# A change to a kernel

A Trainium2 kernel in raw Bass. Each change is traced through the code before it is run; then its result is given, and at the end why.

## The inputs

The reference program's inputs, by name, type and shape:

~~~text
x: float32 [4, 512, 256]
ctx_1024: float32 [4, 512, 256]
itok_BxS2_4_31999: int32 [4, 512]
ctxb_2048x64: float32 [4, 512, 64]
mask_1xS2_bf0: bool [1, 512]
L0_xattn_m_norm_w: float32 [256]
L0_xattn_in_proj_w: float32 [256, 1288]
L0_xattn_conv_w: float32 [768, 4]
L0_xattn_conv_b: float32 [768]
L0_xattn_dt_bias: float32 [8]
L0_xattn_A_log: float32 [8]
L0_xattn_D_skip: float32 [8]
L0_xattn_gnorm_w: float32 [512]
L0_xattn_out_proj_w: float32 [512, 256]
L0_xattn_ca_ln_w: float32 [256]
L0_xattn_ca_ln_b: float32 [256]
L0_xattn_Wq: float32 [256, 256]
L0_xattn_Wk: float32 [256, 256]
L0_xattn_Wv: float32 [256, 256]
L0_xattn_Wo: float32 [256, 256]
L1_xattn_W_q: float32 [256, 128]
L1_xattn_W_k: float32 [256, 128]
L1_xattn_W_v: float32 [256, 128]
L1_xattn_W_o: float32 [128, 256]
L1_xattn_w1: float32 [256, 256]
L1_xattn_b1: float32 [256]
L1_xattn_w2: float32 [256, 256]
L1_xattn_b2: float32 [256]
L2_xattn_q_norm_g: float32 [256]
L2_xattn_q_norm_b: float32 [256]
L2_xattn_kv_norm_g: float32 [256]
L2_xattn_kv_norm_b: float32 [256]
L2_xattn_Wq: float32 [256, 256]
L2_xattn_Wk: float32 [256, 256]
L2_xattn_Wv: float32 [256, 256]
L2_xattn_Wo: float32 [256, 256]
L2_xattn_bo: float32 [256]
L3_xattn_A: float32 [64, 64]
L3_xattn_Bmat: float32 [256, 64]
L3_xattn_Cmat: float32 [64, 256]
L3_xattn_W_in: float32 [256, 256]
L3_xattn_b_in: float32 [256]
L3_xattn_W_qkv: float32 [768, 256]
L3_xattn_b_qkv: float32 [768]
L3_xattn_W_o: float32 [256, 256]
L3_xattn_b_o: float32 [256]
L3_xattn_W_prog: float32 [256, 64]
L3_xattn_b_prog: float32 [256]
L3_xattn_g1: float32 [256]
L3_xattn_beta1: float32 [256]
L3_xattn_g2: float32 [256]
L3_xattn_beta2: float32 [256]
~~~

## The kernel

This version passes the check below. Parts that the changes do not touch are left out, as marked.

~~~python
from contextlib import ExitStack
import numpy as np
import concourse.bass as bass
from concourse import mybir
F32 = mybir.dt.float32
BF16 = mybir.dt.bfloat16
I32 = mybir.dt.int32
ALU = mybir.AluOpType
ACT = mybir.ActivationFunctionType
AX = mybir.AxisListType.X
P = 128
NB = 4
T = 512
D = 256
KD = D // P
NCH = T // P
NT = NB * NCH
# ... lines 18 to 24 left out
HM = 8
HP = DI // HM
XBC = DI + 2 * NST
XG = XBC // P
# ... lines 29 to 51 left out
QUADS = [(G, q) for G, (c, li, b) in enumerate(STAGES) for q in range(LAYERS[li].quads)]
NQ = len(QUADS)
TURN = NQ // NCH
FIRST_QUAD = [min(i for i, (g, _) in enumerate(QUADS) if g == G) for G in range(NS)]
OCTETS = [(G, w) for G, (c, li, b) in enumerate(STAGES) for w in range(LAYERS[li].quads // 2)]
OCTET_AT = {gw: o for o, gw in enumerate(OCTETS)}
# ... lines 58 to 68 left out
def pack_plan():
    sizes = [
        ("ident", P), ("neghalf", 1), ("inv512", 1),
        ("kvg2", KD), ("kvb2", KD), ("g31", KD), ("b31", KD), ("bk3", KD),
        ("mnorm", KD), ("gnorm", 4), ("convw", XG * CONV), ("convb", XG), ("dtb", HM), ("alog", HM), ("dskip", HM),
# ... lines 74 to 80 stand in the diff
        ("wq3", KD * 256), ("wo3", KD * 256), ("bq3", KD), ("bo3", 256),
        ("win3", KD * 256), ("bin3", KD), ("bmat3", KD * S3), ("g32", KD), ("b32", KD),
        ("at3", S3), ("cmat3", 256),
# ... lines 84 to 91 left out
CUTS = [0] + [PLAN[name][0] for name in ("wk0", "wv0", "inw", "wq0")] + [NPACK]
def after_steps(li):
    step = dict(rd=0, rdT=1, on=2, wo=2, add=3)
# ... lines 95 to 97 left out
    step.update(xT=tp + 1, q=tp + 1, qT=tp + 2, u_hT=tp + 2, u_u=tp + 2, u_out=tp + 3)
# ... lines 99 to 116 left out
def build(nc, x, ctx_in, probs, maskf, pack, kd, vd, out):
    with ExitStack() as stack:
        def sb(name, shape, dt=F32):
            return stack.enter_context(nc.sbuf_tensor(name, shape, dt))
        sems = {}
        def sem(name):
            if name not in sems:
                sems[name] = stack.enter_context(nc.semaphore(name))
            return sems[name]
        W = sb("W", [P, NPACK])
        def w(name, parts=None):
            a, n = PLAN[name]
            v = W[:, a:a + n]
            return v if parts is None else v.rearrange("p (k n) -> p k n", k=parts)
# ... lines 131 to 133 left out
        def wide(ap, n):
            return ap.unsqueeze(2).to_broadcast([P, ap.shape[1], n])
        RES = sb("RES", [P, NT, D])
        res_by_b = RES[:, :, :].rearrange("p (c b) d -> p c b d", b=NB)
        CX = sb("CX", [P, NT, D])
        UTraw = sb("UT", [P, (T + 1) * NB])
# ... lines 140 to 142 left out
        UT = UTraw[0:S3, :].rearrange("p (t b) -> p t b", b=NB)
# ... lines 144 to 149 left out
        negA = sb("negA", [P, HM])
# ... lines 151 to 174 left out
        xc = [a1.take(XG * T).rearrange("p (g t) -> p g t", g=XG) for _ in range(NB)]
# ... lines 176 to 184 left out
        XT = [(arena[:, 17920:18944] if b == 0 else CX[:, (b - 1) * NCH:b * NCH, :].rearrange("p a d -> p (a d)")
               ).rearrange("p (k t) -> p k t", k=KD) for b in range(NB)]
        dts = UTraw[:, 0:12 * NT * HM].rearrange("p (i a h) -> p i a h", i=12, a=NT)
        Hst = SSraw[:, :].rearrange("p (b n) -> p b n", b=NB)
        a2 = Carve(arena[:, rest:17920])
        class Room:
            def __init__(self, at, seg, i):
                self.y, self.y2, self.xdt, self.zt, self.xr, self.xw, uT = (at.take(DI) for _ in range(7))
                self.uT = uT.rearrange("p (k n) -> p k n", k=4)
                self.seg = seg.rearrange("p (h n) -> p h n", h=HM)
                self.BG = sb(f"BG{i}", [P, 2, P])
                self.st = sb(f"stm{i}", [P, 4])
# ... lines 197 to 203 stand in the diff
        Ks = [kroom.take(KD * T).rearrange("p (g t) -> p g t", g=KD) for _ in range(4)]
        Vs = [a3.take(NCH * D).rearrange("p (k n) -> p k n", k=NCH) for _ in range(4)]
# ... lines 206 to 218 left out
        ps = stack.enter_context(nc.psum_tensor("ps", [P, 8, 512], F32))
        bank = [[ps[:, 4 * s + i, :] for i in range(4)] for s in range(2)]
        psT = ps[:, 4, :]
# ... lines 222 to 227 stand in the diff
            b, at = divmod(k, NCH)
            return None if at == 0 else (b, 2 * (at - 1) + j)
        def number(bg):
            return bg[0] * XG + bg[1]
        def early_out(i):
            at = (ps[:, i // 2, :] if i < 8 else psT if i < 10 else psX[0])
            return at[:, i % 2 * D:i % 2 * D + D]
        warm = sb("warm", [P, 1])
# ... lines 236 to 250 left out
        def _(sp):
# ... lines 252 to 270 left out
            for k in range(NT):
                b, kt = divmod(k, NCH)
                sp.wait_ge(sem("c_dve"), k + 1)
# ... lines 274 to 301 left out
        def _(pool):
# ... lines 303 to 306 left out
            pool.memset(ones_b[:, :], 1.0).then_inc(sem("zeroed"), 1)
            for i in range(NF):
                ins = pool.memset(xpad[i][:, 0:CONV - 1], 0.0)
            ins.then_inc(sem("zeroed"), 1)
# ... lines 311 to 318 left out
            def sum_probs():
                pool.wait_ge(sem("pb_in"), 16)
                nc.gpsimd.tensor_tensor(pbs, pb[:, :, 0, :], pb[:, :, 1, :], ALU.add).then_inc(sem("mod_pb"), 1)
                for i in range(2, NCH):
                    pool.wait_ge(sem("mod_pb"), i - 1)
                    nc.gpsimd.tensor_tensor(pbs, pbs, pb[:, :, i, :], ALU.add).then_inc(sem("mod_pb"), 1)
            def gate_root(k):
# ... lines 326 to 329 left out
                nc.gpsimd.tensor_scalar(t[:, 1:2], t[:, 0:1], 1.0 / DI, 4.0 * EPS, ALU.mult, ALU.add).then_inc(sem("m2_ve"), 1)
# ... lines 331 to 338 left out
            for k in range(NT):
                if k + 2 < NT:
                    c_root(k + 2)
                if k % NCH == NCH - 1 and k + 1 < NT:
# ... lines 343 to 358 stand in the diff
                    norm("pre", 3, 0)
                    norm("pre", 4, 1)
# ... lines 361 to 365 left out
            pool.memset(UT[:, 0, :], 0.0).then_inc(sem("zeroed"), 1)
# ... lines 367 to 382 left out
        def _(act):
            act.wait_ge(sem("par_c"), 16)
            nc.scalar.activation(warm[:, :], col("bk3", 0), ACT.Identity)
            def ctx_ev(k):
                X, s = side[k % 2], k % 2
                act.wait_ge(sem("c_tpn"), k + 1)
# ... lines 389 to 405 left out
            def ctx_values(k):
                act.wait_ge(sem("c_proj"), 4 * k + 3)
                nc.scalar.copy(VS[k % 2][:, 0:384], side[k % 2][0][:, 0:384]).then_inc(sem("c_act"), 1)
            def keep_xT(b):
                act.wait_ge(sem("xt_tp"), 2 * b + 1)
                if b == 0:
                    act.wait_ge(sem("zeroed"), 2)
                nc.scalar.activation(XT[b][:, 0, :], item[0], ACT.Identity, scale=col("mnorm", 0)).then_inc(sem("xt_act"), 1)
            def keep_item(k, j):
# ... lines 415 to 420 left out
                g = f % XG
                nc.scalar.copy(xpad[f % NF][:, CONV - 1:], item[j])
                nc.scalar.activation(acc[f % NF], item[j], ACT.Identity, bias=col("convb", g),
                                     scale=col("convw", g * CONV + CONV - 1)).then_inc(sem("m_fa"), 1)
            def silu(k, j):
# ... lines 426 to 428 left out
                b, g = divmod(f, XG)
                act.wait_ge(sem("m_fc"), (f + 1) * (CONV - 1))
                if f == (NB - 1) * XG:
# ... lines 432 to 434 left out
            for k in range(NT):
# ... lines 436 to 438 left out
                    ctx_ev(k + 1)
                if k == 3:
# ... lines 441 to 449 stand in the diff
                    keep_item(k, 0)
                    keep_item(k, 1)
# ... lines 452 to 454 left out
                if k < NT - 1:
                    keep_item(k, 0)
# ... lines 457 to 464 stand in the diff
                    ins = nc.scalar.activation(first_xT_of[b][:, kk, :], first_bank(b)[:, kk * P:(kk + 1) * P], ACT.Identity,
                                               bias=col("lnb0", kk), scale=col("lng0", kk))
                ins.then_inc(sem("L0_xT"), 1)
            def first_qT(b):
                act.wait_ge(sem("L0_q"), b + 1)
# ... lines 470 to 476 stand in the diff
                r, X = rooms[k % 2], bank[k % 2]
                def intra_weights():
# ... lines 479 to 481 left out
                    for i in range(2):
                        ins = nc.scalar.activation(r.seg[:, 4 * i:4 * i + 4, :].rearrange("p g n -> p (g n)"), X[1 + i], ACT.Exp)
                    ins.then_inc(sem("m_E"), 1)
                if k < NT:
# ... lines 486 to 492 left out
                    nc.scalar.copy(r.BG[:, 0, :], X[0][:, 0:NST])
                    nc.scalar.copy(r.xr, X[3]).then_inc(sem("m_xr"), 1)
                    if k == 0:
                        intra_weights()
                        decays()
                if k:
# ... lines 499 to 501 left out
                    nc.scalar.copy(rooms[(k - 1) % 2].uT.rearrange("p k n -> p (k n)"), bank[(k - 1) % 2][1]).then_inc(sem("m_uT"), 1)
# ... lines 503 to 530 left out
            act.wait_ge(sem("weights"), 2)
            def keep_last_uT():
                act.wait_ge(sem("m_utp"), NT)
                act.wait_ge(sem("m_out"), NT - 2)
                nc.scalar.copy(rooms[(NT - 1) % 2].uT.rearrange("p k n -> p (k n)"), bank[(NT - 1) % 2][1]).then_inc(sem("m_uT"), 1)
# ... lines 536 to 542 left out
            def evac_xT(name, n, i, g=None, bias=None):
                act.wait_ge(sem(f"{name}_xtp"), n)
                src = psX[i]
                if g is None:
                    nc.scalar.copy(xT[i].rearrange("p k n -> p (k n)"), src[:, 0:D]).then_inc(sem(f"{name}_xT"), 1)
# ... lines 548 to 572 left out
            def chain_of(o, b):
# ... lines 574 to 606 left out
                nc.scalar.copy(UT[:, c * P + 1:(c + 1) * P + 1, b], psX[i][0:S3, 0:P]).then_inc(sem("u_out"), 1)
# ... lines 608 to 629 left out
            def keep_values(Q):
# ... lines 631 to 641 left out
                else:
                    nc.scalar.copy(ov[o % 2][:, q % 2 * P:(q % 2 + 1) * P], psT[:, 0:P]).then_inc(sem("u_cv"), 1)
# ... lines 644 to 678 left out
        def _(dve):
            def mask_parts():
                nc.vector.tensor_scalar(m_tmp[:, 0, :], m_row[:, :].bitcast(I32), -1e9, None, ALU.mult).then_inc(sem("mod_dve"), 1)
# ... lines 682 to 684 left out
                nc.vector.tensor_tensor(m_tmp[:, 1, :], m_tmp[:, 0, :], m_part[:, 0, :], ALU.subtract).then_inc(sem("mod_dve"), 1)
# ... lines 686 to 688 left out
                nc.vector.tensor_tensor(m_tmp[:, 2, :], m_tmp[:, 1, :], m_part[:, 1, :], ALU.subtract).then_inc(sem("mod_dve"), 1)
                dve.wait_ge(sem("mod_dve"), 5)
                nc.vector.tensor_copy(m_part[:, 2, :], m_tmp[:, 2, :]).then_inc(sem("mod_dve"), 1)
            def mod_rows():
                dve.wait_ge(sem("mod_mm"), 2)
                nc.vector.tensor_tensor(cm[S3:, :], item[0][S3:S3 + NB, 0:D], w("bprog3")[S3:S3 + NB, :],
                                        ALU.add).then_inc(sem("mod_dve"), 1)
            own = dict(stats=0, sums=0)
            def norm_stats(kind, n, i, src):
# ... lines 698 to 702 left out
                nc.vector.tensor_scalar(st[i][:, 8:9], st[i][:, 7:8], EPS, None, ALU.add).then_inc(sem(f"{kind}_ve"), 1)
            def norm_rows(kind, n, i, src, dst):
                dve.wait_ge(sem(f"{kind}_rs"), n)
                nc.vector.tensor_scalar(dst, src, st[i][:, 6:7], st[i][:, 9:10], ALU.subtract,
                                        ALU.mult).then_inc(sem(f"{kind}_nrm"), 1)
            def ctx_norm(k):
# ... lines 709 to 711 left out
                if k >= 2:
                    dve.wait_ge(sem("c_tpn"), k - 1)
# ... lines 714 to 722 left out
            def ctx_values(k):
# ... lines 724 to 726 left out
                dve.wait_ge(sem("c_act"), k + 1)
                if k == 0:
                    dve.wait_ge(sem("par_v"), 16)
                nc.vector.tensor_tensor(VS[s][:, 640:896], X[1][:, 256:512], w("bv3"), ALU.add).then_inc(sem("c_dve"), 1)
            def x_square(k):
# ... lines 732 to 739 left out
                if c == NCH - 1:
                    dve.wait_ge(sem("x_ss"), k + 1)
                    nc.vector.tensor_scalar(stx[:, 1, b, :], stx[:, 0, b, :], 1.0 / D, EPS, ALU.mult,
                                            ALU.add).then_inc(sem("x_ve"), 1)
# ... lines 744 to 748 left out
            def keep_xT(b):
                dve.wait_ge(sem("xt_tp"), 2 * b + 2)
                nc.vector.tensor_scalar(XT[b][:, 1, :], item[1], col("mnorm", 1), None, ALU.mult).then_inc(sem("xt_dve"), 1)
            def conv(k, j):
# ... lines 753 to 755 left out
                g = f % XG
                dve.wait_ge(sem("m_fa"), f + 1)
                for i in range(CONV - 1):
                    if i:
                        dve.wait_ge(sem("m_fc"), f * (CONV - 1) + i)
                    nc.vector.scalar_tensor_tensor(acc[f % NF], xpad[f % NF][:, i:i + T], col("convw", g * CONV + i),
                                                   acc[f % NF], ALU.mult, ALU.add).then_inc(sem("m_fc"), 1)
            def out_weights():
                dve.wait_ge(sem("par1"), 16)
                for k in range(4):
                    ins = nc.vector.tensor_scalar(w("outw", 4)[:, k, :], w("outw", 4)[:, k, :], col("gnorm", k), None, ALU.mult)
                ins.then_inc(sem("weights"), 1)
            def late_weights():
                dve.wait_ge(sem("par_late"), 16)
                nc.vector.tensor_scalar(at2[0:S3, 0:S3], W[0:S3, PLAN["at3"][0]:PLAN["at3"][0] + S3], 0.5, None, ALU.mult)
                nc.vector.tensor_scalar(bq3[:, :], w("bq3"), L3.scale, None, ALU.mult)
                nc.vector.tensor_scalar(half16q[:, :], w("half16"), L1.scale, None, ALU.mult)
                nc.vector.tensor_copy(cm[0:S3, :], W[0:S3, PLAN["cmat3"][0]:PLAN["cmat3"][0] + D]).then_inc(sem("weights"), 1)
            d = lambda k: dts[:, k, :, :]
            def time_steps(b):
                dve.wait_ge(sem("m_dt0"), b + 1)
                ins = nc.vector.tensor_tensor(dts[:, 0, b::NB, :], item[0][:, 0:NCH * HM].rearrange("p (c h) -> p c h", c=NCH),
                                              w("dtb").unsqueeze(1).to_broadcast([P, NCH, HM]), ALU.add)
# ... lines 779 to 815 stand in the diff
            ctx_norm(1)
            dve.wait_ge(sem("early_in"), 32)
            nc.vector.tensor_scalar(keep, keep.bitcast(I32), -1.0, 1.0, ALU.mult, ALU.add)
# ... lines 819 to 821 left out
            dve.wait_ge(sem("zeroed"), 2)
            for k in range(NT):
# ... lines 824 to 840 left out
                if k == NT - 2:
                    softplus_series()
# ... lines 843 to 848 stand in the diff
                if at == NCH - 1 and b + 1 < NB:
                    x_square(NCH * (b + 1) + at)
# ... lines 851 to 857 left out
                    out_weights()
            def first_stats(b):
# ... lines 860 to 865 stand in the diff
                if k == 1:
                    dve.wait_ge(sem("m_silu"), NB * XG)
                if k == NT // 2:
                    late_weights()
                if k == NT - 1:
                    first_rows(0)
# ... lines 872 to 882 stand in the diff
                    elif k >= 2:
                        dve.wait_ge(sem("m_intra"), k - 1)
                    nc.vector.tensor_tensor(hv(r.xdt), hv(r.xr), wide(dts[:, 10, k, :], HP), ALU.mult).then_inc(sem("m_xdt"), 1)
                    if k >= 2:
                        dve.wait_ge(sem("m_utp"), k - 1)
                    if c:
# ... lines 889 to 891 left out
                        nc.vector.tensor_tensor(hv(r.y), hv(X[1]), wide(dec[:, 0, k, :], HP), ALU.mult).then_inc(sem("m_y"), 1)
                    dve.wait_ge(sem("m_zt"), k + 1)
                    nc.vector.scalar_tensor_tensor(r.zt, r.zt, 1.0, X[3], ALU.add, ALU.mult).then_inc(sem("m_zs"), 1)
                    dve.wait_ge(sem("m_xD"), k + 1)
                    if c:
                        dve.wait_ge(sem("m_y"), Y_AT[k] + 1)
                        nc.vector.tensor_tensor(r.y, r.y, r.y2, ALU.add).then_inc(sem("m_y"), 1)
                if k:
                    dve.wait_ge(sem("m2_rs"), k)
                    dve.wait_ge(sem("m_out"), k)
                    nc.vector.scalar_tensor_tensor(RES[:, k - 1, :], bank[(k - 1) % 2][0][:, 0:D],
                                                   rooms[(k - 1) % 2].st[:, 2:3], RES[:, k - 1, :],
                                                   ALU.mult, ALU.add).then_inc(sem("m_x1"), 1)
# ... lines 905 to 909 left out
                if k < NT:
# ... lines 911 to 913 left out
                    nc.vector.tensor_tensor(r.y, r.y if c else r.y2, X[2], ALU.add).then_inc(sem("m_y"), 1)
                    dve.wait_ge(sem("m_y"), Y_AT[k + 1] - 1)
                    dve.wait_ge(sem("m_zs"), k + 1)
                    nc.vector.tensor_tensor(r.y, r.y, r.zt, ALU.mult).then_inc(sem("m_y"), 1)
                    if 0 < c < NCH - 1:
                        dve.wait_ge(sem("m_xw"), k + 1)
                        nc.vector.tensor_tensor(hv(r.xdt), hv(Hst[:, b, :]), wide(dec[:, 2, k, :], HP), ALU.mult).then_inc(sem("m_Hd"), 1)
# ... lines 921 to 927 left out
                    elif k < FT:
                        dve.wait_ge(sem("m_Hd"), k - NB + 1)
                        dve.wait_ge(sem("m_state"), k + 1)
                        nc.vector.tensor_tensor(Hst[:, b, :], r.xdt, X[3], ALU.add).then_inc(sem("m_H"), 1)
            q, X = rooms[(NT - 1) % 2], bank[(NT - 1) % 2]
            def last_sum():
                dve.wait_ge(sem("m2_rs"), NT)
                dve.wait_ge(sem("m_out"), NT)
                nc.vector.scalar_tensor_tensor(RES[:, NT - 1, :], X[0][:, 0:D], q.st[:, 2:3], RES[:, NT - 1, :],
                                               ALU.mult, ALU.add).then_inc(sem("m_x1"), 1)
# ... lines 938 to 945 left out
            def add(dst, src, other, name, n):
                nc.vector.tensor_tensor(dst, src, other, ALU.add).then_inc(sem(name), 1)
# ... lines 948 to 951 left out
            def chain_of(o, b):
# ... lines 953 to 959 left out
                nc.vector.reciprocal(rden[:, :], den[:, u0 % 32:u0 % 32 + 8]).then_inc(sem("rd"), 1)
# ... lines 961 to 967 left out
                else:
                    nc.vector.tensor_copy(rdw.rearrange("p (h n) -> p h n", h=8), wide(rden[:, :], 32)).then_inc(sem("rdw"), 1)
# ... lines 970 to 972 left out
                if l.dh == 16:
                    nc.vector.tensor_tensor(oT[i][:, wq, :], ov[o % 2][:, 0:P], X[:, D:D + P], ALU.mult).then_inc(sem("on"), 1)
                else:
                    nc.vector.tensor_tensor(oT[i][:, 0:2, :].rearrange("p a n -> p (a n)"), ov[o % 2], X[:, D:],
                                            ALU.mult).then_inc(sem("on"), 1)
# ... lines 978 to 994 left out
                if li == 2:
                    nc.vector.tensor_tensor(orows[i], X[:, D:2 * D], w("bo2"), ALU.add).then_inc(sem("L2_pre"), 1)
# ... lines 997 to 1005 left out
            def silu_step(c, j):
                n = c * P + j
                dve.wait_ge(sem("r_th"), n + 1)
                nc.vector.scalar_tensor_tensor(R2[0:S3, j + 1, :], th3[:, :], 1.0, psR[0:S3, NB * j:NB * (j + 1)],
                                               ALU.add, ALU.mult).then_inc(sem("r_r"), 1)
# ... lines 1011 to 1029 left out
            def keep_odd_values(Q):
# ... lines 1031 to 1036 left out
                nc.vector.scalar_tensor_tensor(ov[o % 2][:, 0:P], psT[:, 0:P], col("half16", 1), ov[o % 2][:, 0:P], ALU.mult,
                                               ALU.add).then_inc(sem("u_cv"), 1)
            def keep_turned(Q, a):
# ... lines 1040 to 1042 left out
                nc.vector.tensor_copy(PT[:, (4 * Q + a) % 8, :, :].rearrange("p k n -> p (k n)"),
                                      ps[:, a, :]).then_inc(sem("u_ev_dve"), 1)
# ... lines 1045 to 1071 left out
            nc.vector.tensor_scalar(R2[0:S3, 0, :], R2[0:S3, 0, :], 0.5, None, ALU.mult).then_inc(sem("e_half"), 1)
            for i in range((NCH - 1) * NB):
                dve.wait_ge(sem("o_mm"), (i | 1) + 1)
                nc.vector.tensor_tensor(RES[:, i, :], RES[:, i, :], early_out(i), ALU.add).then_inc(sem("o_row"), 1)
            dve.wait_ge(sem("e_r"), P)
            nc.vector.tensor_tensor(SS[0:S3, T - P:, :], R2[0:S3, 1:, :], UT[:, T - P + 1:, :], ALU.add).then_inc(sem("e_half"), 1)
            for b in range(NB):
                dve.wait_ge(sem("o_mm"), (NCH - 1) * NB + b + 1)
                row = RES[:, (NCH - 1) * NB + b, :]
                nc.vector.tensor_tensor(row, row, ps[:, b, 0:D], ALU.add).then_inc(sem("o_row"), 1)
        @block.tensor
        def _(pe):
            mm = nc.tensor.matmul
# ... lines 1085 to 1099 left out
            inw = w("inw", KD)
            def ctx_turn(k):
                X = side[k % 2]
                if k >= 2:
                    pe.wait_ge(sem("c_act"), k - 1)
# ... lines 1105 to 1108 left out
                turn(X[0][:, D:2 * D], cn[k % 2], KD).then_inc(sem("c_tpn"), 1)
            def ctx_keys(k):
                X, s = side[k % 2], k % 2
                pe.wait_ge(sem("c_ev"), k + 1)
                if k >= 2:
                    pe.wait_ge(sem("c_dve"), k - 1)
# ... lines 1115 to 1129 left out
            def items(k, j):
                b, at = divmod(k, NCH)
                if at == 0:
                    if k:
                        pe.wait_ge(sem("m_fa"), b * XG + j - 1)
# ... lines 1135 to 1137 left out
                    for c in range(NCH):
                        ins = nc.tensor.transpose(item[j][:, c * P:(c + 1) * P], NX[:, c, j * P:(j + 1) * P], ident)
# ... lines 1140 to 1147 left out
                else:
                    pe.wait_ge(sem("m_fa"), f - 1)
# ... lines 1150 to 1153 left out
                g = f % XG
                for kk in range(KD):
                    ins = mm(item[j], inw[:, kk, DI + g * P:DI + (g + 1) * P], XT[b][:, kk, :], start=kk == 0, stop=kk == KD - 1)
                ins.then_inc(sem("m_in"), 1)
            def time_steps(b):
                pe.wait_ge(sem("m_fa"), b * XG + 1)
                for c in range(NCH):
                    for kk in range(KD):
# ... lines 1162 to 1167 stand in the diff
                    ctx_turn(k + 1)
                if k == NT - 1:
# ... lines 1170 to 1175 stand in the diff
                if k < NT - 1:
                    items(k, 1)
                if k % NCH == 1:
                    time_steps(k // NCH)
                if k == 2:
                    pe.wait_ge(sem("m_fa"), 3)
                    pe.wait_ge(sem("mod_pb"), NCH - 1)
                    for b in range(NB):
                        ins = mm(item[0][0:S3, b:b + 1], pbs[:, b, :], w("inv512"), start=True, stop=True)
                    ins.then_inc(sem("mod_mm"), 1)
                if k == 3:
# ... lines 1187 to 1201 stand in the diff
            def first_q(b):
                pe.wait_ge(sem("L0_xT"), b + 1)
                proj_T(first_bank(b)[:, D:], "wq0", first_xT_of[b], L0.groups).then_inc(sem("L0_q"), 1)
            for k in range(NT):
                r, X = rooms[k % 2], bank[k % 2]
                if k == 1:
                    pe.wait_ge(sem("m_dec"), 1)
                    pe.wait_ge(sem("c_dve"), NT)
                    pe.wait_ge(sem("m_fa"), NB * XG)
                c, b = divmod(min(k, NT - 1), NB)
# ... lines 1212 to 1225 stand in the diff
                    for g in range(4):
                        nc.tensor.transpose(X[3][:, g * P:(g + 1) * P], xs[:, g, part], ident)
                    nc.tensor.transpose(X[0][:, 0:P], xs[:, 4, part], ident)
                    mm(X[0][:, P:2 * P], xs[:, 4, part], xs[:, 5, part], start=True, stop=True).then_inc(sem("m_rows"), 1)
# ... lines 1230 to 1234 left out
                if k < NT:
                    pe.wait_ge(sem("m_E"), k + 1)
                    if c:
                        pe.wait_ge(sem("m_H"), k - NB + 1)
                        mm(X[1], xs[:, 5, part], Hst[:, b, :], start=True, stop=True).then_inc(sem("m_z"), 1)
                if k > FT:
                    turn_last_rows()
                if k < NT:
                    pe.wait_ge(sem("m_xr"), k + 1)
                    for kk in range(KD):
                        ins = mm(X[3], XT[b][:, kk, part], inw[:, kk, 0:DI], start=kk == 0, stop=kk == KD - 1)
                    ins.then_inc(sem("m_z"), 1)
                if k:
                    pe.wait_ge(sem("m_uT"), k)
                    proj(bank[(k - 1) % 2][0][:, 0:D], "outw", rooms[(k - 1) % 2].uT, D, 4).then_inc(sem("m_out"), 1)
                if k == NT - 1:
                    pe.wait_ge(sem("weights"), 2)
                    pe.wait_ge(sem("m_y"), Y_AT[NT - 1] - 1)
                    for b in FIRST_AT[NT - 2]:
                        first_turn(b)
                    for b in FIRST_AT[NT - 2]:
# ... lines 1256 to 1262 stand in the diff
                                 stop=True)
                    ins.then_inc(sem("m_intra"), 1)
                    if k < FT:
                        pe.wait_ge(sem("m_xw"), k + 1)
                        pe.wait_ge(sem("m_zs"), k + 1)
                        mm(X[3], r.BG[:, 0, :], r.xw, start=True, stop=True).then_inc(sem("m_state"), 1)
# ... lines 1269 to 1277 left out
            def last_out():
                pe.wait_ge(sem("m_uT"), NT)
                proj(bank[(NT - 1) % 2][0][:, 0:D], "outw", rooms[(NT - 1) % 2].uT, D, 4).then_inc(sem("m_out"), 1)
# ... lines 1281 to 1294 left out
            def chain_of(o, b):
# ... lines 1296 to 1340 left out
                for kk in range(KD):
                    ins = mm(X[0:S3, 0:P], w("bmat3", KD)[:, kk, :], hT[i][:, kk, :], start=kk == 0, stop=kk == KD - 1)
                ins.then_inc(sem("u_u"), 1)
                if c + 1 < NCH:
# ... lines 1345 to 1351 stand in the diff
            def last_preload(part):
                a3 = PLAN["at3"][0]
                weight = W[0:S3, a3:a3 + S3]
                at = (NCH - 1) * P
                if part == 0:
                    pe.wait_ge(sem("r_last"), NCH - 1)
                    pe.wait_ge(sem("u_out"), NB * NCH - 1)
                    mm(psR[0:S3, :], weight, UT[:, at:at + P, :].rearrange("p t b -> p (t b)"),
                       start=True, stop=True, skip_group_check=True).then_inc(sem("e_pre"), 1)
                else:
                    pe.wait_ge(sem("u_out"), NB * NCH)
                    mm(psR[0:S3, NB:].rearrange("p (t b) -> p t b", b=NB)[:, :, NB - 1], weight, UT[:, at + 1:at + P, NB - 1],
                       start=False, stop=True, skip_group_check=True)
            def early_outs(h):
                for i in EARLY_OUT.get(h, ()):
# ... lines 1367 to 1372 left out
                    mm(early_out(i), SS[:, c * P:(c + 1) * P, b], cm[:, :], start=True, stop=True).then_inc(sem("o_mm"), 1)
# ... lines 1374 to 1389 left out
            def scores(Q):
# ... lines 1391 to 1401 left out
                for g in range(4):
                    rows = slice(32 * g, 32 * g + 32)
                    ins = mm(ps[:, g, :], qT[b][rows, q, :], Ks[G % 4][rows, l.key_group(q), :], start=True, stop=l is not L0)
                if l is L0:
                    for g in range(4):
                        rows = slice(32 * g, 32 * g + 3)
                        ins = mm(ps[:, g, :], ones_b[rows, :], m_rows[rows, :], start=False, stop=True)
                ins.then_inc(sem("u_s"), 1)
            def turn_weights(Q, a):
# ... lines 1411 to 1418 left out
                turn((ps[:, 0, :], ps[:, 1, :], psT, psT)[a], Pr[:, a, :], NCH).then_inc(sem("u_tp"), 1)
# ... lines 1420 to 1476 left out
            for b in range(NB):
                mm(ps[:, b, 0:D], SS[:, T - P:, b], cm[:, :], start=True, stop=True).then_inc(sem("o_mm"), 1)
def kernel(**inputs):
# ... lines 1480 to 1488 left out
    def rows(v):
# ... lines 1490 to 1496 left out
    vals = {
# ... lines 1498 to 1504 left out
        "bk3": chan(bqkv[D:2 * D]), "bv3": rows(bqkv[2 * D:]),
        "tri_le": (i[:, None] <= i[None, :]).astype(np.float32),
        "tri_gt": (i[:, None] > i[None, :]).astype(np.float32),
        "ones": np.ones((P, P), np.float32),
        "inw": parts(a("L0_xattn_in_proj_w")), "mnorm": chan(a("L0_xattn_m_norm_w")),
        "gnorm": chan(a("L0_xattn_gnorm_w")),
        "convw": parts(a("L0_xattn_conv_w")), "convb": chan(a("L0_xattn_conv_b")),
        "dtb": rows(a("L0_xattn_dt_bias")), "alog": rows(a("L0_xattn_A_log")), "dskip": rows(a("L0_xattn_D_skip")),
        "outw": parts(a("L0_xattn_out_proj_w")),
# ... lines 1514 to 1517 left out
        "b1": chan(a("L1_xattn_b1")), "b2": rows(a("L1_xattn_b2")),
        "wq2": parts(a("L2_xattn_Wq")), "wo2": parts(a("L2_xattn_Wo")),
        "qg2": chan(a("L2_xattn_q_norm_g")), "qb2": chan(a("L2_xattn_q_norm_b")), "bo2": rows(a("L2_xattn_bo")),
        "wq3": parts(wqkv[:D].T), "wo3": parts(a("L3_xattn_W_o").T), "bq3": chan(bqkv[:D]),
        "bo3": rows(a("L3_xattn_b_o")),
        "win3": parts(a("L3_xattn_W_in").T), "bin3": chan(a("L3_xattn_b_in")), "bmat3": parts(a("L3_xattn_Bmat")),
        "g32": chan(a("L3_xattn_g2")), "b32": chan(a("L3_xattn_beta2")),
# ... lines 1525 to 1530 stand in the diff
    }
    pack = np.zeros((P, NPACK), np.float32)
    for name, (first, n) in PLAN.items():
        pack[:, first:first + n] = vals[name]
    mask = np.zeros((T, 4), np.uint8)
    mask[:, 0] = a("mask_1xS2_bf0").reshape(-1).view(np.uint8)
    nc = bacc.Bacc("TRN2", target_bir_lowering=False, num_devices=1)
    arrays, aps = {}, []
    for name, arr in (("x", a("x")), ("ctx", a("ctx_1024")), ("probs", a("ctxb_2048x64")),
                      ("mask", mask.view(np.int32).reshape(-1)), ("pack", pack)):
        arr = np.ascontiguousarray(arr)
# ... lines 1542 to 1549 left out
~~~

## The check

Each version is built for the chip and then run in the instruction-level simulator with its race detector on. The run must end, and the outputs must be finite and agree with the reference within bounds. A version can fail by a data race, a semaphore race, a deadlock, NaN or inf, wrong values, a read of memory that it has not written, or a refusal by the build. The simulator fills memory that was never written with NaN and refuses most reads of bytes that still belong to an earlier tile.

## Change 1, to the kernel above

~~~diff
--- before.py
+++ after.py
@@ -74,7 +74,7 @@
         ("wk0", KD * 256), ("wk1", KD * 128), ("wk2", KD * 256), ("wk3", KD * 256),
         ("wv0", KD * 256), ("wv1", KD * 128), ("wv2", KD * 256), ("wv3", KD * 256),
         ("wprog3", 256), ("bprog3", 256), ("bv3", 256),
-        ("inw", KD * 1288), ("tri_le", P), ("tri_gt", P), ("ones", P), ("outw", 4 * 256),
+        ("inw", KD * 1288), ("tri_le", P), ("tri_gt", P), ("ones", P), ("head8", HM), ("outw", 4 * 256),
         ("wq0", KD * 256), ("wo0", KD * 256), ("lng0", KD), ("lnb0", KD),
         ("wq1", KD * 128), ("wo1", 256), ("w1", KD * 256), ("w2", KD * 256), ("b1", KD), ("b2", 256),
         ("wq2", KD * 256), ("wo2", 2 * 256), ("qg2", KD), ("qb2", KD), ("bo2", 256),
@@ -197,7 +197,12 @@
         seg0 = a2.take(HM * P)
         seg1 = a2.take(HM * P)
         rooms = [Room(Carve(W[:, PLAN["wk0"][0]:PLAN["wprog3"][0]]), seg0, 0), Room(a2, seg1, 1)]
-        dAm = sb("dAm", [P, HM, P])
+        dAm = sb("dAm", [P, 2, HM, P], BF16)
+        cs_parts = CX[:, 3 * NCH:, :].rearrange("p a d -> p (a d)").bitcast(BF16).rearrange("p (v k n) -> p v k n", v=2, k=NT)
+        ident_b = UTraw[:, 0:P].bitcast(BF16)[:, 0:P]
+        shut = UTraw[:, 0:P].bitcast(BF16)[:, P:2 * P]
+        cs_i = UTraw[:, P:5 * P].bitcast(BF16).rearrange("p (m n) -> p m n", m=NT // 2)
+        cs_j = UTraw[:, 5 * P:9 * P].bitcast(BF16).rearrange("p (m n) -> p m n", m=NT // 2)
         dec = sb("dec", [P, 3, NT, HM])
         a3 = Carve(arena[:, :])
         kroom = Carve(W[:, PLAN["wk0"][0]:PLAN["bv3"][0]])
@@ -222,6 +227,7 @@
         psX = [ps[:, 5, :], ps[:, 6, :]]
         psR = ps[:, 7, :]
         ident = w("ident")
+        cs_T = [ps[:, n, :].bitcast(BF16).rearrange("p (m n) -> p m n", m=NT // 2) for n in (0, 7, 1)]
         side = [[ps[:, 3 * s + i, :] for i in range(3)] for s in range(2)]
         item = [ps[:, 6, :], ps[:, 7, :]]
         def item_of(k, j):
@@ -343,16 +349,24 @@
                     x_root(k // NCH + 1)
                 if k == 0:
                     sum_probs()
-            def masked_dA(k):
-                nc.gpsimd.tensor_tensor(dAm[:, :, :], w("tri_le").unsqueeze(1).to_broadcast([P, HM, P]),
-                                        wide(dts[:, 11, k, :], P), ALU.mult).then_inc(sem("m_dAm"), 1)
-            pool.wait_ge(sem("m_soft"), 19)
+                if k == NT - 3:
+                    pool.wait_ge(sem("c_tpn"), NT)
+                    pool.memset(cs_parts[:, :, :, :], 0.0).then_inc(sem("zeroed"), 1)
+                    pool.wait_ge(sem("zeroed"), 3)
+                    pool.memset(cs_parts[:, 0, :, 32:56], 1.0)
+                    pool.memset(cs_parts[:, 1, :, 0:24], -1.0).then_inc(sem("zeroed"), 1)
+            def head_rows(m):
+                nc.gpsimd.tensor_tensor(dAm[:, m % 2, :, :], cs_j[:, m, :].unsqueeze(1).to_broadcast([P, HM, P]),
+                                        wide(w("head8"), P), ALU.mult).then_inc(sem("m_dAm"), 1)
             pool.wait_ge(sem("par1"), 16)
-            masked_dA(0)
+            pool.wait_ge(sem("m_steps"), 24)
+            head_rows(0)
+            pool.wait_ge(sem("m_steps"), 25)
+            head_rows(1)
             for k in range(NT):
-                if k + 1 < NT:
+                if k % 2 and k + 3 < NT:
                     pool.wait_ge(sem("m_rows"), 2 * k + 1)
-                    masked_dA(k + 1)
+                    head_rows((k + 3) // 2)
                 if k == NT - 2:
                     norm("pre", 1, 0)
                 if k == NT - 1:
@@ -441,9 +455,9 @@
                     act.wait_ge(sem("mod_mm"), 1)
                     nc.scalar.copy(pmT[:, :], item[0][0:S3, 0:NB]).then_inc(sem("mod_pmT"), 1)
                 if k == NT - 2:
-                    act.wait_ge(sem("m_soft"), 3)
-                    nc.scalar.activation(dts[:, 3, :, :], dts[:, 2, :, :], ACT.Exp).then_inc(sem("m_exp"), 1)
-                    nc.scalar.activation(negA[:, :], w("alog"), ACT.Exp).then_inc(sem("m_exp"), 1)
+                    act.wait_ge(sem("m_steps"), 3)
+                    nc.scalar.activation(dts[:, 3, :, :], dts[:, 2, :, :], ACT.Exp).then_inc(sem("m_steps_act"), 1)
+                    nc.scalar.activation(negA[:, :], w("alog"), ACT.Exp).then_inc(sem("m_steps_act"), 1)
                 if k:
                     silu(k - 1, 0)
                 if k == NT - 1:
@@ -457,8 +471,12 @@
                 if k:
                     silu(k - 1, 1)
                 ctx_values(k)
+            act.wait_ge(sem("m_steps"), 23)
+            nc.scalar.copy(cs_parts[:, 1, :, 32:56], cs_parts[:, 0, :, 0:24]).then_inc(sem("m_steps_act"), 1)
             silu(NT - 1, 0)
             silu(NT - 1, 1)
+            act.wait_ge(sem("m_cs"), 4)
+            nc.scalar.copy(cs_i[:, :, :], cs_T[0][:, :, :]).then_inc(sem("m_steps_act"), 1)
             def first_xT(b):
                 act.wait_ge(sem("L0_xtp"), b + 1)
                 for kk in range(KD):
@@ -470,7 +488,7 @@
                 nc.scalar.activation(qT[b][:, 0:L0.quads, :].rearrange("p q n -> p (q n)"), first_bank(b)[:, D:2 * D], ACT.Copy,
                                      scale=L0.scale).then_inc(sem("L0_qT"), 1)
             def decays():
-                act.wait_ge(sem("m_decs"), 1)
+                act.wait_ge(sem("m_cs"), 1)
                 nc.scalar.activation(dec[:, :, :, :].rearrange("p g k n -> p (g k n)"), item[0][:, 0:3 * NT * HM],
                                      ACT.Exp).then_inc(sem("m_dec"), 1)
             for k in range(NT):
@@ -779,37 +797,48 @@
                 ins.then_inc(sem("m_dt"), 1)
             def softplus_front():
                 dve.wait_ge(sem("m_dt"), NB)
-                nc.vector.tensor_scalar(d(1), d(0), 0.0, None, ALU.max).then_inc(sem("m_soft"), 2)
-                dve.wait_ge(sem("m_soft"), 2)
-                nc.vector.scalar_tensor_tensor(d(2), d(1), -2.0, d(0), ALU.mult, ALU.add).then_inc(sem("m_soft"), 1)
+                nc.vector.tensor_scalar(d(1), d(0), 0.0, None, ALU.max).then_inc(sem("m_steps"), 2)
+                dve.wait_ge(sem("m_steps"), 2)
+                nc.vector.scalar_tensor_tensor(d(2), d(1), -2.0, d(0), ALU.mult, ALU.add).then_inc(sem("m_steps"), 1)
             def softplus_series():
-                dve.wait_ge(sem("m_exp"), 1)
-                nc.vector.tensor_scalar(d(4), d(3), 2.0, None, ALU.add).then_inc(sem("m_soft"), 1)
-                dve.wait_ge(sem("m_soft"), 4)
-                nc.vector.reciprocal(d(9), d(4)).then_inc(sem("m_soft"), 1)
-                dve.wait_ge(sem("m_soft"), 5)
-                nc.vector.tensor_tensor(d(5), d(3), d(9), ALU.mult).then_inc(sem("m_soft"), 1)
-                dve.wait_ge(sem("m_soft"), 6)
-                nc.vector.tensor_tensor(d(6), d(5), d(5), ALU.mult).then_inc(sem("m_soft"), 1)
-                dve.wait_ge(sem("m_soft"), 7)
-                nc.vector.tensor_scalar(d(7), d(6), 1.0 / 19, None, ALU.mult).then_inc(sem("m_soft"), 1)
-                series(0, 4)
-            def series(a, b):
-                for n, q in tuple(enumerate((17, 15, 13, 11, 9, 7, 5, 3)))[a:b]:
-                    dve.wait_ge(sem("m_soft"), n + 8)
-                    nc.vector.scalar_tensor_tensor(d(7), d(7), 1.0 / q, d(6), ALU.add, ALU.mult).then_inc(sem("m_soft"), 1)
+                dve.wait_ge(sem("m_steps_act"), 1)
+                nc.vector.tensor_scalar(d(4), d(3), 2.0, None, ALU.add).then_inc(sem("m_steps"), 1)
+                dve.wait_ge(sem("m_steps"), 4)
+                nc.vector.reciprocal(d(9), d(4)).then_inc(sem("m_steps"), 1)
+                dve.wait_ge(sem("m_steps"), 5)
+                nc.vector.tensor_tensor(d(5), d(3), d(9), ALU.mult).then_inc(sem("m_steps"), 1)
+                dve.wait_ge(sem("m_steps"), 6)
+                nc.vector.tensor_tensor(d(6), d(5), d(5), ALU.mult).then_inc(sem("m_steps"), 1)
+                dve.wait_ge(sem("m_steps"), 7)
+                nc.vector.tensor_scalar(d(7), d(6), 1.0 / 19, None, ALU.mult).then_inc(sem("m_steps"), 1)
+                for n, q in enumerate((17, 15, 13, 11, 9, 7, 5, 3)):
+                    dve.wait_ge(sem("m_steps"), n + 8)
+                    nc.vector.scalar_tensor_tensor(d(7), d(7), 1.0 / q, d(6), ALU.add, ALU.mult).then_inc(sem("m_steps"), 1)
             def softplus():
-                series(4, 8)
-                dve.wait_ge(sem("m_soft"), 16)
-                nc.vector.scalar_tensor_tensor(d(8), d(7), 1.0, d(5), ALU.add, ALU.mult).then_inc(sem("m_soft"), 1)
-                dve.wait_ge(sem("m_soft"), 17)
-                nc.vector.scalar_tensor_tensor(d(10), d(8), 2.0, d(1), ALU.mult, ALU.add).then_inc(sem("m_soft"), 1)
-                dve.wait_ge(sem("m_exp"), 2)
-                nc.vector.tensor_scalar(negA[:, :], negA[:, :], -1.0, None, ALU.mult).then_inc(sem("m_exp"), 1)
-                dve.wait_ge(sem("m_exp"), 3)
-                dve.wait_ge(sem("m_soft"), 18)
+                dve.wait_ge(sem("m_steps"), 16)
+                nc.vector.scalar_tensor_tensor(d(8), d(7), 1.0, d(5), ALU.add, ALU.mult).then_inc(sem("m_steps"), 1)
+                dve.wait_ge(sem("m_steps"), 17)
+                nc.vector.scalar_tensor_tensor(d(10), d(8), 2.0, d(1), ALU.mult, ALU.add).then_inc(sem("m_steps"), 1)
+                dve.wait_ge(sem("m_steps_act"), 2)
+                nc.vector.tensor_scalar(negA[:, :], negA[:, :], -1.0, None, ALU.mult).then_inc(sem("m_steps_act"), 1)
+                dve.wait_ge(sem("m_steps_act"), 3)
+                dve.wait_ge(sem("m_steps"), 18)
                 nc.vector.tensor_tensor(d(11), d(10), negA[:, :].unsqueeze(1).to_broadcast([P, NT, HM]),
-                                        ALU.mult).then_inc(sem("m_soft"), 1)
+                                        ALU.mult).then_inc(sem("m_steps"), 1)
+            def decay_parts():
+                cs = item[0][:, 0:NT * HM].rearrange("p (k h) -> p k h", k=NT)
+                part = lambda i: cs_parts[:, 0, :, HM * i:HM * i + HM]
+                nc.vector.tensor_copy(ident_b, ident)
+                nc.vector.tensor_scalar(shut, w("tri_le"), 1.0, 1e30, ALU.subtract, ALU.mult)
+                dve.wait_ge(sem("m_cs"), 1)
+                dve.wait_ge(sem("zeroed"), 4)
+                nc.vector.tensor_copy(part(0), cs).then_inc(sem("m_steps"), 1)
+                dve.wait_ge(sem("m_steps"), 20)
+                nc.vector.tensor_tensor(d(9), cs, part(0), ALU.subtract).then_inc(sem("m_steps"), 1)
+                dve.wait_ge(sem("m_steps"), 21)
+                nc.vector.tensor_copy(part(1), d(9)).then_inc(sem("m_steps"), 1)
+                dve.wait_ge(sem("m_steps"), 22)
+                nc.vector.tensor_tensor(part(2), d(9), part(1), ALU.subtract).then_inc(sem("m_steps"), 1)
             dve.wait_ge(sem("cin0"), 16)
             dve.wait_ge(sem("par_c"), 16)
             ctx_norm(0)
@@ -843,6 +872,7 @@
                 if k == NT - 1:
                     softplus()
                     ctx_keys(k)
+                    decay_parts()
                 conv(k, 0)
                 if k == NT - 1:
                     conv(k, 1)
@@ -860,6 +890,10 @@
                 norm_stats("pre", b + 1, b % 2, RES[:, b, :])
             def first_rows(b):
                 norm_rows("pre", b + 1, b % 2, RES[:, b, :], first_nrm[b])
+            dve.wait_ge(sem("m_cs"), 2)
+            nc.vector.tensor_copy(cs_j[:, 0, :], cs_T[2][:, 0, :]).then_inc(sem("m_steps"), 1)
+            dve.wait_ge(sem("m_cs"), 3)
+            nc.vector.tensor_copy(cs_j[:, 1:, :], cs_T[1][:, 1:, :]).then_inc(sem("m_steps"), 1)
             hv = lambda a: a.rearrange("p (h n) -> p h n", h=HM)
             for k in range(NT):
                 r, X, (c, b) = rooms[k % 2], bank[k % 2], divmod(k, NB)
@@ -872,11 +906,8 @@
                     first_rows(1)
                 if k < NT:
                     dve.wait_ge(sem("m_xr"), k + 1)
-                    nc.vector.tensor_tensor(r.BG[:, 1, :], X[0][:, P:2 * P], w("tri_le"), ALU.mult).then_inc(sem("m_M"), 1)
-                    dve.wait_ge(sem("m_M"), 2 * k + 1)
-                    if k == 0:
-                        dve.wait_ge(sem("m_E"), 1)
-                    nc.vector.tensor_tensor(r.seg, r.seg, r.BG[:, 1, :].unsqueeze(1).to_broadcast([P, HM, P]),
+                    dve.wait_ge(sem("m_E"), k + 1)
+                    nc.vector.tensor_tensor(r.seg, r.seg, X[0][:, P:2 * P].unsqueeze(1).to_broadcast([P, HM, P]),
                                             ALU.mult).then_inc(sem("m_M"), 1)
                     if 2 <= k < FT + 2:
                         dve.wait_ge(sem("m_H"), k - 1)
@@ -1162,6 +1193,13 @@
                         ins = mm(item[0][:, c * HM:(c + 1) * HM], XT[b][:, kk, c * P:(c + 1) * P], inw[:, kk, DI + XBC:],
                                  start=kk == 0, stop=kk == KD - 1)
                 ins.then_inc(sem("m_dt0"), 1)
+            def decays():
+                pe.wait_ge(sem("m_fa"), NB * XG - 1)
+                pe.wait_ge(sem("m_steps"), 19)
+                for q, name in enumerate(("tri_le", "tri_gt", "ones")):
+                    ins = mm(item[0][:, q * NT * HM:(q + 1) * NT * HM], w(name), dts[:, 11, :, :].rearrange("p a h -> p (a h)"),
+                             start=True, stop=True)
+                ins.then_inc(sem("m_cs"), 1)
             ctx_turn(0)
             for k in range(NT):
                 if k + 1 < NT:
@@ -1170,6 +1208,8 @@
                     items(k, 0)
                     items(k, 1)
                 ctx_keys(k)
+                if k == NT - 1:
+                    decays()
                 if k < NT - 1:
                     items(k, 0)
                 ctx_values(k)
@@ -1187,15 +1227,20 @@
                     pe.wait_ge(sem("m_fa"), 5)
                     a = PLAN["wprog3"][0]
                     mm(item[0][S3:S3 + NB, 0:D], pmT[:, :], W[0:S3, a:a + D], start=True, stop=True).then_inc(sem("mod_mm"), 1)
+            pe.wait_ge(sem("m_steps_act"), 4)
+            pe.wait_ge(sem("m_fa"), NB * XG)
+            pe.wait_ge(sem("c_act"), NT - 1)
+            pe.wait_ge(sem("c_dve"), NT - 1)
+            for m in range(NT // 2):
+                ins = nc.tensor.transpose(cs_T[1 if m else 2][:, m, :], cs_parts[:, 1, 2 * m:2 * m + 2, :].rearrange("p k n -> p (k n)"), ident_b)
+                if m == 0:
+                    ins.then_inc(sem("m_cs"), 1)
+            ins.then_inc(sem("m_cs"), 1)
+            for m in range(NT // 2):
+                ins = nc.tensor.transpose(cs_T[0][:, m, :], cs_parts[:, 0, 2 * m:2 * m + 2, :].rearrange("p k n -> p (k n)"), ident_b)
+            ins.then_inc(sem("m_cs"), 1)
             pe.wait_ge(sem("c_act"), NT)
-            pe.wait_ge(sem("c_dve"), NT - 1)
-            pe.wait_ge(sem("m_fa"), NB * XG - 1)
             pe.wait_ge(sem("weights"), 1)
-            pe.wait_ge(sem("m_soft"), 19)
-            for q, name in enumerate(("tri_le", "tri_gt", "ones")):
-                ins = mm(item[0][:, q * NT * HM:(q + 1) * NT * HM], w(name), dts[:, 11, :, :].rearrange("p a h -> p (a h)"),
-                         start=True, stop=True)
-            ins.then_inc(sem("m_decs"), 1)
             def first_turn(b):
                 pe.wait_ge(sem("pre_nrm"), b + 1)
                 turn(first_bank(b)[:, 0:D], first_nrm[b], KD).then_inc(sem("L0_xtp"), 1)
@@ -1212,14 +1257,20 @@
                 part = slice(c * P, (c + 1) * P)
                 xs = xc[b]
                 if k < NT:
-                    pe.wait_ge(sem("m_dAm"), k + 1)
                     if k >= 2:
                         pe.wait_ge(sem("m_uT"), k - 1)
                         pe.wait_ge(sem("m_x1"), k - 1)
                         pe.wait_ge(sem("m_H" if k < FT + 2 else "m_zs"), k - 1)
+                    m, rows = k // 2, slice(k % 2 * 64, k % 2 * 64 + 64)
                     for i in range(2):
-                        ins = mm(X[1 + i], w("tri_gt"), dAm[:, 4 * i:4 * i + 4, :].rearrange("p h n -> p (h n)"),
-                                 start=True, stop=True)
+                        mm(X[1 + i].rearrange("p (h n) -> p h n", n=P), ident_b, shut.unsqueeze(1).to_broadcast([P, 4, P]),
+                           start=True, stop=False)
+                    pe.wait_ge(sem("m_dAm"), k // 2 + 1)
+                    if k == 0:
+                        pe.wait_ge(sem("m_steps_act"), 5)
+                    for i in range(2):
+                        ins = mm(X[1 + i], cs_i[rows, m, :], dAm[rows, m % 2, 4 * i:4 * i + 4, :].rearrange("p h n -> p (h n)"),
+                                 start=False, stop=True)
                     ins.then_inc(sem("m_rows"), 1)
                     if k < NB:
                         pe.wait_ge(sem("m_silu"), XG * (k + 1))
@@ -1256,7 +1307,7 @@
                         first_q(b)
                     pe.wait_ge(sem("m_zs"), NT - 1)
                 if k < NT:
-                    pe.wait_ge(sem("m_M"), 2 * k + 2)
+                    pe.wait_ge(sem("m_M"), k + 1)
                     pe.wait_ge(sem("m_xdt"), k + 1)
                     for h in range(HM):
                         ins = mm(X[2][:, h * HP:(h + 1) * HP], r.seg[:, h, :], r.xdt[:, h * HP:(h + 1) * HP], start=True,
@@ -1345,7 +1396,7 @@
                     yield from queries("pre", L0, n + NB, b, next_steps(NEXT, 7), ("u_out", n))
             def preload(c):
                 a3 = PLAN["at3"][0]
-                pe.wait_ge(sem("zeroed"), 3)
+                pe.wait_ge(sem("zeroed"), 5)
                 pe.wait_ge(sem("u_out"), NB * (c + 1))
                 mm(psR, W[0:S3, a3:a3 + P], UT[:, c * P:(c + 1) * P, :].rearrange("p t b -> p (t b)"),
                    start=True, stop=True, skip_group_check=True)
@@ -1525,6 +1576,7 @@
         "at3": half(a("L3_xattn_A").T), "cmat3": half(a("L3_xattn_Cmat")), "wprog3": half(a("L3_xattn_W_prog").T),
         "bprog3": rows(a("L3_xattn_b_prog")),
         "half16": np.stack([i // 16 % 2 == 0, i // 16 % 2 == 1], 1).astype(np.float32),
+        "head8": ((i[:, None] % 8 == np.arange(8)) & (i[:, None] % 32 < 24)).astype(np.float32),
         "neghalf": np.full((P, 1), -0.5, np.float32),
         "inv512": np.full((P, 1), 1.0 / T, np.float32),
         "eyeb": (i[:, None] == S3 + np.arange(NB)[None, :]).astype(np.float32),
~~~

### Trace

1. The hunks in order.
 - Pack: `head8` (8 columns) is added between `ones` and `outw`.
 - Buffers: `dAm` becomes `[P, 2, HM, P]` BF16. `cs_parts` views CX rows 12..15. `ident_b`, `shut`, `cs_i`, `cs_j` view UTraw.
 - `cs_T` views PSUM banks 0, 7, 1 as BF16.
 - Pool: memsets of `cs_parts` (`zeroed` 3 and 4) and `head_rows(m)`, eight in place of sixteen `masked_dA`.
 - ACT: renamed semaphores, a copy into `cs_parts[:, 1, :, 32:56]`, a copy of bank 0 into `cs_i`.
 - DVE: `m_soft` becomes `m_steps`; `decay_parts`; two copies into `cs_j`; the separate mask multiply is dropped, so `m_M` counts one per k.
 - PE: `decays` moves into the loop; sixteen transposes; per k, a `shut` matmul plus a K=64 matmul into X[1], X[2]; `m_M` wait k+1.
 - `preload` waits `zeroed` 5; `vals` gains `head8`.

2. Space and shapes. `dAm` was 8*128*4 = 4096 bytes per partition and is 2*8*128*2 = 4096. CX rows 12..15 hold 1024 fp32 = 2048 bf16 = 2*16*64, so n = 64. XT[1..3] end at CX row 12, so there is no overlap. `dts` slot i is UTraw columns 128i..128i+127: `ident_b` and `shut` lie on d(0), `cs_i` on d(1)..d(4), `cs_j` on d(5)..d(8). d(9), d(10), d(11) stay free of them. Their old readers are finished by `m_steps` 18, which DVE waits for. Closed.

3. Arithmetic. After transposing, rows 0..23 of `cs_i` hold the three parts of the cumulative sum and rows 32..55 hold 1. `cs_j` has -1 and the parts in those places. `head8` keeps rows with r%8 == h and r%32 < 24. The K=64 product is cs_j - cs_i for head h, which equals the old `tri_gt` by `tri_le*dA` sum for i <= j. `shut` adds -1e30 where `tri_le` is 0, so Exp gives 0 and the dropped mask is not missed. Three bf16 parts keep about 24 bits. No wrong value here.

4. `m_steps` count: 2, 3, then 4, 5, 6, 7, 8, eight terms to 16, then 17, 18, 19, decay parts 20 to 23, `cs_j` 24 and 25. `m_steps_act`: ACT 1 and 2, DVE 3 after waiting for 2, ACT 4 after `m_steps` 23 (later than DVE's 3), ACT 5. `m_cs`: 1 to 4, all PE. `zeroed`: ones 1, xpad 2, zeros 3, constants 4, UT 5, matching `preload`. No wait can be met by a different increment.

5. Does DVE read `tri_le` for `shut` before the DMA is known to have landed? `shut` precedes the `m_cs` wait. However, softplus input came through `m_dt0`, a PE product on `inw`, which lies in the same CUTS piece. PE's own wait for that piece is in left-out lines, and `inw` could not have been read without it. The order is transitive.

6. Does the moved `decays` deadlock? At k = 15 PE issues both items and `ctx_keys`, then waits `m_fa` 23 and `m_steps` 19. `m_fa` 23 is ACT's `keep_item(15, 0)`, which comes after `silu(14, 0)` and not after DVE's iteration 15 work. `m_steps` 19 ends `softplus`, before DVE's `ctx_keys(15)`. DVE then waits `m_cs` 1 and `zeroed` 4. Pool's step at k = 13 waits `c_tpn` 16, after `c_root(15)` has been issued in that same trip. ACT's `m_steps` 23 wait follows `ctx_values(15)`, which PE issues right after `decays`. No cycle appears.

7. `head_rows` slots: m = 0 and 1 are filled up front. At odd k = 1, 3, ..., 11 Pool waits `m_rows` 2k+1 and fills m = 2..7. For k = 1, `m_rows` 3 says the products of k = 0 and 1 are done with slot 0. At k = 13, k + 3 < 16 fails, so it stops at m = 7. PE waits `k // 2 + 1`, at most 8. Closed.

8. PSUM banks of the transposes. Before writing, PE waits `m_fa` 24 (bank 7 = item[1] drained), `c_act` 15 and `c_dve` 15 (side[0], banks 0..2, of k = 14 drained). Values go to bank 1 for m = 0 (`cs_T[1 if m else 2]`), bank 7 for m = 1..7, and bank 0 for the v = 0 set. A bf16 transpose writes 128 elements, even and word aligned, which the Trainium skill's PSUM page asks for. Legal.

9. Release of each bank after its reader.
 - Bank 0: ACT copies it into `cs_i`, `m_steps_act` 5. PE waits 5 at k = 0 before the K=64 products, and X[0] is written after those. Closed.
 - Bank 7: DVE's `m_steps` 25 copy. X[3] of k = 1 is bank 7, and PE waits `m_M` 1 inside k = 0, a later DVE instruction. Closed.
 - Bank 1: DVE reads `cs_T[2][:, 0, :]`, bytes 0..255 of bank 1, after `m_cs` 2, and signals `m_steps` 24. Who waits for 24 before bank 1 is rewritten?

10. PE after the first transpose: fifteen more transposes, `c_act` NT, `weights` 1, then loop k = 0. `k >= 2` is false, so no wait precedes `mm(X[1 + i]..., ident_b, shut..., start=True, stop=False)`. With k = 0 and i = 0, X[1] = `bank[0][1]` = `ps[:, 1, :]`, the whole of bank 1. The wait that would carry `m_steps` 24, `pe.wait_ge(sem("m_dAm"), k // 2 + 1)`, comes after both `shut` matmuls.

11. Can an earlier wait cover it? `c_act` 16 is ACT's `ctx_values(15)`, before ACT's wait for `m_cs` 4 and independent of `cs_j`. `weights` 1 is DVE's `out_weights()`, called inside the loop that ends before the `cs_j` copies, so it precedes them in DVE order. `m_steps_act` 4 depends only on `m_steps` 23. Nothing orders the DVE read of bank 1 before PE's write. DVE also has conv(15, 0) and conv(15, 1) queued ahead of the copy, so PE may even arrive first. The same page says a PE write and a VectorE read in one bank and quadrant at once is an error.

12. Remaining places. `m_E` k+1 on DVE matches PE's own use. X[0] is the only PSUM input of the seg multiply. UT's memset covers part of `ident_b`; the waits before it are in left-out lines. K=64 operands start at partition 0 or 64 on both sides.

13. Weighing: counts, spaces and arithmetic hold, and no cycle was found. The unordered pair on bank 1 at k = 0 exists on every schedule, and the detector should report it first. If values were let through, `cs_j` for m = 0 could be spoiled as well. The forecast is a data race.

Verdict before the run: it fails with a data race (chance of passing: 4 in 100).

### Result

The version failed with a data race.

~~~text
PsumBankConflict: PSUM bank conflict (core 0): DVE READ(ps) and the earlier PE WRITE(ps) both use PSUM bank 1, partitions 0-31, and nothing orders them: the earlier instruction is PE instruction #553 and engine DVE is only synchronized with PE instructions through #537.
Prior Instruction I-12538 :  PE Matmult wait:S[weights]>=1 out=[dt.float32@ps_set+512:[[4096, 128], [1, 512]]] in=[dt.bfloat16@UT_set+128:[[4104, 128], [0, 4], [1, 128]], dt.bfloat16@UT_set:[[4104, 128], [1, 128]]] start_tensor_calc=True stop_tensor_calc=False tile_size=(128, 128) tile_position=(0, 0) 
Current Instruction I-7266 : DVE TensorCopy wait:S[m_cs]>=2 out=[dt.bfloat16@UT_set+1280:[[4104, 128], [1, 128]]] in=[dt.bfloat16@ps_set+1024:[[8192, 128], [1, 128]]]  update:S[m_steps]++1
~~~

## Trying a fix

Steps 9 to 11 found it. PE #553, I-12538, is the k = 0 `shut` matmul into bank 1 behind `weights` 1; DVE's I-7266 reads that bank after `m_cs` 2 and signals `m_steps` 24. PE must wait for 24 before the loop.

~~~diff
--- before.py
+++ after.py
@@ -1241,4 +1241,5 @@
             ins.then_inc(sem("m_cs"), 1)
             pe.wait_ge(sem("c_act"), NT)
+            pe.wait_ge(sem("m_steps"), 24)
             pe.wait_ge(sem("weights"), 1)
             def first_turn(b):
~~~

The wait puts DVE's read of bank 1 before both `shut` matmuls. DVE reaches count 24 from `m_cs` 2, already signalled, and its convolutions need no product of the k loop, so no cycle forms. Count 25 follows 24 on DVE, so the semaphore stays ordered. Banks 0 and 7 have later waits of their own. The risk left is a second fault in the reuse of UT, whose memset waits are not printed. Chance of passing: 84 in 100.

The patched version passed the check.

The run passes, so the bank conflict is gone in the simulator; the patched version was not run on a chip. The patch cures the fault. The wait has to stand before the k = 0 `shut` matmul into bank 1. At its place before the loop it orders the same work, because between it and that matmul PE has only its wait for `weights` 1. Bank 2's `shut` matmul is held too, since it follows bank 1's in PE's program order. Only if bank 2's were issued ahead of the wait could it overlap the first `cs_j` copy. The pass also shows no second fault in the reuse of UT.

## Why change 1 failed

A PSUM bank lent to a transpose is free again only when its reader has finished, and the wait that says so has to stand before the next owner's first write. Before the change DVE borrowed nothing in bank 1 after the context work, so `c_act` and `c_dve` covered it, and the first product there stood behind `m_dAm`. The change lent the bank out and put the `shut` matmuls ahead of `m_dAm`.

The kernel could also go wrong on a chip, though no run shows it: the Trainium skill's PSUM page says a TensorE write and a VectorE read of one bank and quadrant at the same time raise an error, and that the reader mostly gets wrong data. If PE is first, `cs_j` for m = 0 takes 16-bit halves of the fp32 `shut` product instead.

The trace in hindsight. The forecast was right, and steps 9 to 11 decided it: they asked who waits for the last reader of each borrowed bank, and for bank 1 found that wait only after the write.

Step 7 holds, for a reason it leaves unsaid: `m_rows` rises twice per k, so 2k+1 is the first increment of trip k, which follows the K=64 products of that trip. For k = 1 that is 3.

Step 12 rested on left-out lines for the UT memset; the patched version's pass speaks for that in the simulator only.

To carry over. When a change borrows a PSUM bank for temporary data, find the wait by which the next writer of that bank learns that the borrowed data has been read, and check that it stands before the first write, not merely before a later matmul of the same group.
